# A change to a kernel

A Trainium2 kernel in raw Bass. Each change is traced through the code before it is run; then its result is given, and at the end why.

## The inputs

From the reference program:

~~~python
kernel_name = 'mk_conv_seq_d4_conv_nchw64_578b1a'
~~~

The reference program's inputs, by name, type and shape:

~~~text
x: float32 [4, 64, 64, 64]
L0_conv_dwh_w: float32 [64, 1, 3, 1]
L0_conv_dwh_b: float32 [64]
L0_conv_dww_w: float32 [64, 1, 1, 3]
L0_conv_dww_b: float32 [64]
L0_conv_conv_w: float32 [64, 64, 1, 1]
L0_conv_conv_b: float32 [64]
L0_conv_bn_g: float32 [64]
L0_conv_bn_b: float32 [64]
L0_conv_bn_m: float32 [64]
L0_conv_bn_v: float32 [64]
L0_conv_ln_g: float32 [64]
L0_conv_ln_b: float32 [64]
L0_conv_in_proj_w: float32 [256, 64]
L0_conv_convd_w: float32 [128, 1, 4]
L0_conv_convd_b: float32 [128]
L0_conv_x_proj_w: float32 [36, 128]
L0_conv_dt_proj_w: float32 [128, 4]
L0_conv_dt_proj_b: float32 [128]
L0_conv_A_log: float32 [128, 16]
L0_conv_Dp: float32 [128]
L0_conv_out_proj_w: float32 [64, 128]
L1_conv_hd_w: float32 [96, 64]
L1_conv_hm_in_w: float32 [384, 96]
L1_conv_hm_conv_w: float32 [192, 1, 4]
L1_conv_hm_conv_b: float32 [192]
L1_conv_hm_xproj_w: float32 [198, 192]
L1_conv_hm_dproj_w: float32 [192, 6]
L1_conv_hm_dproj_b: float32 [192]
L1_conv_hm_A_log: float32 [192, 96]
L1_conv_hm_D: float32 [192]
L1_conv_hm_out_w: float32 [96, 192]
L1_conv_hu_w: float32 [64, 96]
L1_conv_hn_gamma: float32 [64]
L1_conv_hn_beta: float32 [64]
L1_conv_hn_mean: float32 [64]
L1_conv_hn_var: float32 [64]
L1_conv_wd_w: float32 [96, 64]
L1_conv_wm_in_w: float32 [384, 96]
L1_conv_wm_conv_w: float32 [192, 1, 4]
L1_conv_wm_conv_b: float32 [192]
L1_conv_wm_xproj_w: float32 [198, 192]
L1_conv_wm_dproj_w: float32 [192, 6]
L1_conv_wm_dproj_b: float32 [192]
L1_conv_wm_A_log: float32 [192, 96]
L1_conv_wm_D: float32 [192]
L1_conv_wm_out_w: float32 [96, 192]
L1_conv_wu_w: float32 [64, 96]
L1_conv_wn_gamma: float32 [64]
L1_conv_wn_beta: float32 [64]
L1_conv_wn_mean: float32 [64]
L1_conv_wn_var: float32 [64]
L2_conv_w1: float32 [32, 64, 3, 3]
L2_conv_b1: float32 [32]
L2_conv_w2: float32 [9, 32, 1, 1]
L2_conv_b2: float32 [9]
L3_conv_in_proj_w: float32 [256, 64]
L3_conv_conv_w: float32 [128, 4]
L3_conv_conv_b: float32 [128]
L3_conv_x_proj_w: float32 [36, 128]
L3_conv_dt_proj_w: float32 [128, 4]
L3_conv_dt_proj_b: float32 [128]
L3_conv_A_log: float32 [128, 16]
L3_conv_D: float32 [128]
L3_conv_out_proj_w: float32 [64, 128]
L3_conv_proj_w: float32 [64, 64]
L3_conv_proj_b: float32 [64]
L3_conv_ln_g: float32 [64]
L3_conv_ln_b: float32 [64]
~~~

## The kernel

This version passes the check below. Parts that the changes do not touch are left out, as marked.

~~~python
from contextlib import ExitStack
import numpy as np
import concourse.bass as bass
from concourse import mybir
F32 = mybir.dt.float32
BF16 = mybir.dt.bfloat16
ALU = mybir.AluOpType
ACT = mybir.ActivationFunctionType
AX_X = mybir.AxisListType.X
B, C, H, W = 4, 64, 64, 64
L = H * W
NT = B * L
TOK = 512
ROWS = TOK // W
# ... lines 15 to 17 left out
HIST = 3
SLOT = HIST + TOK
PADR = 2 * H + 3
PADW = W + 2
# ... lines 22 to 24 left out
DX = 192
NX = 96
RX = 6
EX = 96
JB = DX // 64
SEQ = 64
NSEQ = TOK // SEQ
TB = 2 * SEQ
JQ = DX // 16
# ... lines 34 to 40 left out
        def sb(name, shape):
            return ctx.enter_context(nc.sbuf_tensor("a_" + name, shape, F32))
# ... lines 43 to 53 left out
        ident = sb("ident", [128, 128])
        scale = sb("scale", [128, 1])
# ... lines 56 to 70 left out
        s_img = [sem(f"a_image_loaded{n}") for n in range(4)]
# ... lines 72 to 79 left out
        CHUNKS = [(0, 0, 2 * ROWS + 1), (0, 2 * ROWS + 1, 5 * ROWS + 1), (0, 5 * ROWS + 1, H), (1, 0, H)]
# ... lines 81 to 228 left out
def phase_mamba(nc, sem, ident_in, tag, w, u_s, res_s, out_s, reset, final):
    with ExitStack() as ctx:
        def sb(name, shape, dtype=F32):
            return ctx.enter_context(nc.sbuf_tensor(tag + name, shape, dtype))
# ... lines 233 to 236 left out
        ident = sb("ident", [128, 128])
# ... lines 238 to 269 left out
        sp = sb("softplus", [D, TOK])
# ... lines 271 to 285 left out
        pf = ps("pf", [128, TOK])
# ... lines 287 to 289 left out
        py = ps("py", [128, 2, TOK])
# ... lines 291 to 306 left out
        s_res = [sem(tag + "residual0"), sem(tag + "residual1")]
        s_ready, s_done, s_out = sem(tag + "ready"), sem(tag + "tile_done"), sem(tag + "stored")
# ... lines 309 to 312 left out
        s_bb, s_cb, s_a, s_c = (sem(tag + n) for n in ("b_bcast", "c_bcast", "decay", "c_copied"))
        s_b, s_h, s_g, s_y = (sem(tag + n) for n in ("dbx", "states", "c_times_h", "y_added"))
        s_clear, s_sel = sem(tag + "sel_cleared"), sem(tag + "sel_made")
        s_st, s_yz, s_o = (sem(tag + n) for n in ("state_kept", "gated", "out_proj"))
# ... lines 317 to 325 left out
        with nc.Block() as block:
# ... lines 327 to 574 left out
            def _(pool):
                tt = nc.gpsimd.tensor_tensor
# ... lines 577 to 611 left out
            def _(pe):
# ... lines 613 to 644 left out
                def add(i, p, n):
# ... lines 646 to 696 left out
                for n in range(NS - LAG, NS):
                    add(TILES - 1, 1, n)
# ... lines 699 to 705 stand in the diff
        def ps(name, shape):
            return ctx.enter_context(nc.psum_tensor(tag + name, shape, F32))
        ident = sb("ident", [128, 128])
        tri = sb("tri", [128, TB])
        mask = sb("mask", [128, JB * TB])
# ... lines 711 to 742 left out
        pieces = sb("pieces", [128, 3, JB * TB], BF16)
        bct = sb("bct", [128, 2, 2 * 2 * NX])
        lt = sb("lt", [128, 2, 2 * JQ, TB], BF16)
        cbuf = sb("cbuf", [128, 2, 16, DX])
        rbuf = sb("rbuf", [128, 2, 16, DX])
# ... lines 748 to 757 stand in the diff
        pf = ps("pf", [128, 512])
        s_w, s_prep, s_wps, s_aexp, s_ac = (sem(tag + n) for n in ("weights", "prep_step", "weight_product", "a_exp", "a_step"))
        s_go, s_xt, s_pd = sem(tag + "prepared"), sem(tag + "input"), sem(tag + "pieces_stored")
        s_pad, s_clip, s_asel, s_dec = (sem(tag + n) for n in ("input_cleared", "a_clipped", "a_pieces", "decay_made"))
        s_lt = [sem(tag + "pieces_loaded0"), sem(tag + "pieces_loaded1")]
        s_ff, s_fe = sem(tag + "front_full"), sem(tag + "front_free")
        s_th, s_tz, s_act, s_ln, s_dt, s_sf, s_sfx = (sem(tag + n) for n in ("sig_x", "sig_z", "act_step", "log", "dt",
                                                                            "prefix", "suffix"))
        s_p1, s_rest, s_p2, s_pc = (sem(tag + n) for n in ("piece1", "piece_rest", "piece2", "piece3"))
        s_dx, s_dxt, s_e, s_c, s_r = (sem(tag + n) for n in ("dx", "dx_turned", "exponents", "c_made", "ratio_made"))
        s_x, s_z, s_wd, s_add, s_tr = (sem(tag + n) for n in ("products", "sums", "weighted", "added", "tree"))
# ... lines 769 to 775 stand in the diff
        TURNS = (NT2 - 2) // BODY
        TERM_S = (0, 0, 0, 1, 1, 1, 2, 2)
        TERM_A = (0, 1, 2, 0, 1, 2, 0, 1)
        Y_AT, O_AT, X_AT, DT_AT, BC_AT, Z_AT = 2, 3, 4, 5, 6, 7
        Y_SLOTS = {8: (0, 1), 9: (2, 3), 10: (4,), 11: (5,)}
# ... lines 781 to 791 stand in the diff
            return i >> bits if isinstance(i, int) else (i >> bits).with_bounds(min_val=0, max_val=1)
        def bodies(eng):
            yield 0, 0, 0, True, False
            with eng.Fori(0, TURNS) as m:
                for k in range(1, BODY + 1):
# ... lines 797 to 803 stand in the diff
        inT = raw[0:EX, 128:128 + 2 * DX]
        outw2 = raw[0:EX, 512:512 + 2 * DX].rearrange("e (j g d) -> e j g d", j=JB, g=2)
        upT = raw[0:EX, 1024:1024 + C]
        xpr2 = raw[0:RX, 1280:1280 + 2 * DX].rearrange("r (j g d) -> r j g d", j=JB, g=2)
        dtT = raw[0:RX, 1792:1792 + DX]
# ... lines 809 to 819 left out
        with nc.Block() as block:
            @block.sync
            def _(sp):
                def ld(dst, src):
                    sp.dma_start(dst, src).then_inc(s_w, 16)
                ld(ident[:], ident_in)
                for i in range(8):
                    ld(am[16 * i:16 * i + 16].rearrange("p (m n) -> p m n", n=NX),
                       w["alog"].rearrange("(m d) n -> d m n", d=16))
                for g in range(2):
                    q = slice(64 * g, 64 * g + 64)
                    ld(cols[q], w["cols"].rearrange("(j d) n -> d j n", j=JB))
# ... lines 832 to 838 stand in the diff
                        q = slice(64 * g, 64 * g + 64)
                        src = x_s[:, g * HT * TOK:(g + 1) * HT * TOK].rearrange("c (b h w) -> c b h w", b=2, w=W)
                        if vertical:
                            src = src[:, bass.ds(b2, 1), :, bass.ds(row, NSEQ)].squeeze(1)
                            dst = xt3[q, HIST:HIST + SEQ, half * NSEQ:(half + 1) * NSEQ]
                        else:
                            src = src[:, bass.ds(b2, 1), bass.ds(row, NSEQ), :].squeeze(1)
                            dst = xt3[q, half * NSEQ:(half + 1) * NSEQ, HIST:HIST + SEQ]
                        sp.dma_start(dst, src).then_inc(s_xt, 16)
# ... lines 848 to 870 stand in the diff
                v = nc.vector
                k = [0]
                def step(ins):
                    k[0] += 1
# ... lines 875 to 886 stand in the diff
                step(v.memset(consts[:], 1e-5))
# ... lines 888 to 916 left out
                for j in range(JB):
                    for g in range(2):
                        q = slice(64 * g, 64 * g + 64)
                        v.tensor_copy(wo[q, j, q], pz[q, 0, j * 64:j * 64 + 64])
                dve.wait_ge(s_aexp, 1)
# ... lines 922 to 928 stand in the diff
                    step(v.tensor_scalar(am, am, 5.0, None, ALU.min))
# ... lines 930 to 936 left out
                    v.scalar_tensor_tensor(asel, around, pick[:, 2:3], asel, ALU.mult, ALU.add).then_inc(s_asel, 1)
# ... lines 938 to 941 left out
                def make_xc(F, q):
                    dve.wait_ge(s_th, F + 1)
                    v.tensor_tensor(xc[:, q].rearrange("p j t -> p (j t)"), pf[:, 0:JB * TB], th[:],
                                    ALU.mult).then_inc(s_fe, 1)
                def prefix(F):
                    dve.wait_ge(s_dt, F + 1)
                    v.tensor_tensor_scan(sf[:], mask[:], dt[:], 0.0, ALU.mult, ALU.add).then_inc(s_sf, 1)
                def make_gate(F, q):
                    dve.wait_ge(s_tz, F + 1)
                    v.tensor_tensor(gate[:, q], pf[:, 0:JB * TB], th[:], ALU.mult).then_inc(s_fe, 1)
# ... lines 952 to 955 left out
                def product(T, par, P, bc_done):
# ... lines 957 to 960 left out
                    if P == 0:
                        dve.wait_ge(s_dxt, T + 1)
                        dve.wait_ge(s_fe, bc_done)
                    if P % 8 == 0:
                        dve.wait_ge(s_c, T * GRP + 3 * ch + 3)
# ... lines 966 to 971 left out
                    for m in range(2):
                        ins = v.scalar_tensor_tensor(
                            xr[:, P % 3, m * DX:(m + 1) * DX], cbuf[:, ch % 2, (n + m) % 16, :],
                            bct[:, par, g * 2 * NX + n + m:g * 2 * NX + n + m + 1], pdx[:, g * DX:(g + 1) * DX],
                            ALU.mult, ALU.mult)
                    ins.then_inc(s_x, 1)
                def dx_copy(F):
# ... lines 979 to 999 stand in the diff
                a_pieces()
# ... lines 1001 to 1035 left out
            def _(act):
# ... lines 1037 to 1066 left out
                def sig_z(f):
                    act.wait_ge(s_ff, f + 1)
                    a.activation(th[:], pf[:, 0:JB * TB], ACT.Sigmoid).then_inc(s_tz, 1)
                def parts(f):
                    act.wait_ge(s_ff, f + 1)
                    a.activation(ab[:], pf[:, 0:JB * TB], ACT.Abs).then_inc(s_act, 1)
                    a.activation(rl[:], pf[:, 0:JB * TB], ACT.Relu).then_inc(s_fe, 1)
# ... lines 1074 to 1078 left out
                def bc_copy(f, q):
                    act.wait_ge(s_ff, f + 1)
                    a.activation(bct[:, q], pf[:, 0:4 * NX], ACT.Copy).then_inc(s_fe, 1)
                def piece1(F):
                    act.wait_ge(s_sfx, F + 1)
                    if not (isinstance(F, int) and F == 0):
                        act.wait_ge(s_pd, F * 96)
                    a.activation(pieces[:, 0], sfx[:], ACT.Copy).then_inc(s_p1, 1)
                def piece2(F):
                    act.wait_ge(s_rest, F + 1)
                    a.activation(pieces[:, 1], rest[:], ACT.Copy).then_inc(s_p2, 1)
# ... lines 1090 to 1097 stand in the diff
                        a.activation(to[:], pf[:, 0:TB], ACT.Identity, bias=bsc[:, 1:2],
                                     scale=bsc[:, 0:1]).then_inc(s_fe, 1)
                def c_group(T, ch, j, free):
                    G = 3 * ch + j
                    if free:
                        act.wait_ge(s_z, T * PAIRS + 8 * ch - 8)
                    act.wait_ge(s_e, T * GRP + 2 * GRP + G + 1)
# ... lines 1105 to 1123 stand in the diff
                        act.wait_ge(s_fe, bc_done)
                    for P in mine[part:] if part == len(CUTS) - 1 else mine[part:part + 1]:
                        g, n, i = P // 48, (P % 48) * 2, SCALED.index(P)
                        if not start or i >= RING:
                            act.wait_ge(s_z, T * PAIRS + (SCALED[i - RING] + 1 if i >= RING else
                                                          SCALED[i - RING] + 1 - PAIRS))
                        for m in range(2):
                            ins = a.activation(tb[:, i % RING, m, :], tri[:], ACT.Copy,
                                               scale=bct[:, q, g * 2 * NX + n + m:g * 2 * NX + n + m + 1])
                        ins.then_inc(s_tb, 1)
                def r_group(T, ch, j, free):
                    G = 3 * ch + j
                    if free:
                        act.wait_ge(s_wd, T * PAIRS + 8 * ch - 6)
                    a.activation(rbuf[:, ch % 2, :, 64 * j:64 * j + 64].rearrange("p n (b d) -> p b n d", b=2),
                                 pe_e[:, G % 2 * 2:G % 2 * 2 + 2, :].rearrange("p b (n d) -> p b n d", d=32),
                                 ACT.Sigmoid, bias=R_BIAS, scale=-1.0).then_inc(s_r, 1)
# ... lines 1141 to 1150 left out
                for d in range(13, 16):
                    last = a.activation(decay[:, :, :, d], asel.rearrange("p (m n) -> p m n", n=NX), ACT.Identity,
                                        scale=low4[:, d:d + 1])
                last.then_inc(s_dec, 1)
                for j in range(2):
# ... lines 1156 to 1166 stand in the diff
                    for ch in range(12):
                        if ch == 11:
                            if last:
                                break
                            TT, nx, free, slot, ready = F, 0, True, q, base + BC_AT + 1
                        else:
                            TT, nx, free, slot, ready = T, ch + 1, not (first and ch == 0), par, None
                        fresh = first and ch == 0
# ... lines 1175 to 1182 left out
                        if not last:
# ... lines 1184 to 1186 left out
                                bc_copy(base + BC_AT, q)
                            if ch == 7:
# ... lines 1189 to 1195 stand in the diff
                            if ch == 3:
                                sig_x(base + X_AT)
# ... lines 1198 to 1205 left out
            def _(pool):
                tt = nc.gpsimd.tensor_tensor
                pool.wait_ge(s_go, 1)
                def steps(F):
                    pool.wait_ge(s_ln, F + 1)
                    tt(dt[:], rl[:], ab[:], ALU.subtract).then_inc(s_dt, 1)
# ... lines 1212 to 1222 left out
                def remainder(F):
                    pool.wait_ge(s_p1, F + 1)
                    tt(rest[:], sfx[:], pieces[:, 0], ALU.subtract).then_inc(s_rest, 1)
# ... lines 1226 to 1253 stand in the diff
                        pool.wait_ge(s_ff, T * 6 + Y_AT + 1)
                    tt(yb[:, :, g, :], sm[:, g, 0].rearrange("p (j d) -> p j d", j=JB),
                       sm[:, g, 1].rearrange("p (j d) -> p j d", j=JB), ALU.add).then_inc(s_add, 1)
# ... lines 1257 to 1261 left out
                for d in range(11, 13):
                    last = nc.gpsimd.tensor_scalar(decay[:, :, :, d], asel.rearrange("p (m n) -> p m n", n=NX),
                                                   low4[:, d:d + 1], None, ALU.mult)
                last.then_inc(s_dec, 1)
                for T, par, half, first, last in bodies(pool):
# ... lines 1267 to 1281 stand in the diff
                                make_dx(F, q)
                            if U == 26:
                                suffix(F)
                            if U == 29:
                                remainder(F)
# ... lines 1287 to 1293 stand in the diff
                pe.wait_ge(s_w, 16 * NW)
                t.matmul(pe_e[:, 0, 0:2 * DX], down2, inT, start=True, stop=True).then_inc(s_wps, 1)
                for kk in range(JB):
                    t.matmul(pe_e[:, 1 + kk, 0:DX], xpr2[:, kk].rearrange("r g d -> r (g d)"), dtT, start=True,
# ... lines 1298 to 1301 left out
                pe.wait_ge(s_go, 1)
                def front_bias(f, row):
                    if not (isinstance(f, int) and f == 0):
                        pe.wait_ge(s_fe, f)
# ... lines 1306 to 1335 left out
                def gate_proj(F, f, j):
                    if j == 0:
                        pe.wait_ge(s_fe, f)
# ... lines 1339 to 1346 left out
                def turn_dx(F, used):
                    pe.wait_ge(s_dx, F + 1)
                    if used is not None:
                        pe.wait_ge(s_x, used)
                    for j in range(JB):
                        mm = t.matmul(pdx[:, 0:2 * DX].rearrange("p (g e) -> p g e", g=2)[:, :, 64 * j:64 * j + 64],
                                      dx[:, j, :], ident[:].rearrange("p (g e) -> p g e", g=2), start=True, stop=True)
                    mm.then_inc(s_dxt, 1)
                def turn_y(T, q, f, k):
# ... lines 1356 to 1362 stand in the diff
                    else:
                        mm = t.matmul(dst, yb[:, j].rearrange("p g d -> p (g d)"), ident[:], start=False, stop=True)
                        if k == 2 * JB - 1:
                            mm.then_inc(s_ff, 1)
                def out_proj(f, j):
                    if j == 0:
                        pe.wait_ge(s_fe, f)
# ... lines 1370 to 1372 left out
                def fill(T, par, ch, j, b):
                    G = 3 * ch + j
                    if b == 0:
                        pe.wait_ge(s_r, T * GRP + G + 1)
                    g, n0 = ch // 6, ch % 6 * 16
                    for h in range(2):
                        m = j * 4 + 2 * b + h
                        dst = pe_e[:, G % 2 * 2 + b, :].rearrange("p (n d) -> p n d", d=32)[:, :, 16 * h:16 * h + 16]
                        mm = t.matmul(dst, lt[:, par, g * JQ + m, :], decay[:, m, n0:n0 + 16, :], start=True, stop=True)
                    if b == 1:
                        mm.then_inc(s_e, 1)
# ... lines 1384 to 1419 left out
                for T, par, half, first, last in bodies(pe):
                    F, q = T + 1, 1 - par
                    base = T * 6
                    for P in range(PAIRS):
                        ch, at = P // 8, P % 8
# ... lines 1425 to 1459 left out
                                gate_proj(F, base + Z_AT, P - 51)
                for k in range(2 * JB):
# ... lines 1462 to 1468 stand in the diff
        def ps(name, shape):
# ... lines 1470 to 1475 stand in the diff
        w2T = sb("w2T", [2 * MID, K9])
        w2 = sb("w2", [2 * MID, 2, K9])
# ... lines 1478 to 1486 left out
        sm = sb("sm", [128, BLK * 2])
# ... lines 1488 to 1498 left out
        s_w, s_prep, s_go = sem("f_weights"), sem("f_prep_step"), sem("f_prepared")
        s_h, s_h1, s_h2, s_l, s_lx = sem("f_conv1"), sem("f_biased"), sem("f_leaky"), sem("f_logits"), sem("f_shifted")
        s_d, s_ex, s_nw, s_t = sem("f_softmax_step"), sem("f_exp"), sem("f_weights_negated"), sem("f_transposed")
# ... lines 1502 to 1507 stand in the diff
            if isinstance(i, int):
                return i // TPB * (H + 1) + i % TPB * ROWS
            return (i >> 3).with_bounds(min_val=0, max_val=1) * (H + 1) + (i & 7) * ROWS
# ... lines 1511 to 1517 left out
            yield HT - 1, 1, (HT - 1) // 2, False, False
# ... lines 1519 to 1530 stand in the diff
                        i = m * 2 + p
                        sp.wait_ge(s_sum, i * (K9 - 1) + 2 * (K9 - 1))
                        for g in range(2):
                            q = slice(g * C, (g + 1) * C)
                            t = m * 2 + p + g * HT
                            sp.dma_start(x_s[:, bass.ds(t * TOK, TOK)], ot[q, p, :]).then_inc(s_out[p], 16)
# ... lines 1537 to 1540 left out
                sp.dma_start(slots_s[:, 0, 0:HIST], zero[:]).then_inc(s_edge, 16)
# ... lines 1542 to 1545 left out
            def _(dve):
                v = nc.vector
                k = [0]
                def step(ins):
# ... lines 1550 to 1555 stand in the diff
                v.memset(sel[:], 0.0)
# ... lines 1557 to 1573 left out
                def shifted(T):
                    dve.wait_ge(s_l, T + 1)
                    v.tensor_tensor(lg[:], pl[:, 0:BLK * 2 * K9].rearrange("p (m n) -> p m n", n=K9),
                                    b2r[:].unsqueeze(1).broadcast_to([128, BLK * 2, K9]), ALU.add).then_inc(s_d, 1)
# ... lines 1578 to 1591 left out
                def spread(T):
                    if not (isinstance(T, int) and T == 0):
                        dve.wait_ge(s_t, T)
                    v.tensor_scalar(lg[:, :, CENTER:CENTER + 1], lg[:, :, CENTER:CENTER + 1], 2.0, None,
                                    ALU.add).then_inc(s_nw, 1)
# ... lines 1597 to 1606 left out
                def product(T, n):
                    dve.wait_ge(s_wb, T * K9 + n + 1)
                    dve.wait_ge(s_sum, T * (K9 - 1) + max(n, 1))
                    v.tensor_tensor(pr[:, n, :].rearrange("p (r c) -> p r c", c=W),
                                    pw[:, n % 3, :].rearrange("p (r c) -> p r c", c=W),
                                    acc[:, bass.ds(row(T) + n // 3, ROWS), n % 3:n % 3 + W], ALU.mult).then_inc(s_pr, 1)
# ... lines 1613 to 1615 left out
                spread(0)
# ... lines 1617 to 1622 stand in the diff
                        if more and n == 1:
# ... lines 1624 to 1634 left out
            def _(act):
                a = nc.scalar
                act.wait_ge(s_w, 16 * NW)
                act.wait_ge(s_go, 1)
                def biased(T):
# ... lines 1640 to 1642 left out
                    a.activation(h1[:], ph[0:2 * MID, :], ACT.Identity, bias=b1[:]).then_inc(s_h1, 1)
# ... lines 1644 to 1668 left out
            def _(pool):
                tt = nc.gpsimd.tensor_tensor
# ... lines 1671 to 1680 left out
            def _(pe):
# ... lines 1682 to 1707 left out
                def spread(T, p, n):
                    if n == 0:
                        pe.wait_ge(s_wt, T + 1)
                    if n >= 3 or not (isinstance(T, int) and T == 0):
# ... lines 1712 to 1723 stand in the diff
                        spread(T, p, n)
# ... lines 1725 to 1731 left out
def build(nc, ins, out):
    seq_s = nc.dram_tensor("seq_s", [C, NT], F32).ap()
    hn_s = nc.dram_tensor("hn_s", [C, TILES + 1, SLOT], F32).ap()
    first_s = nc.dram_tensor("first_s", [C, NT], F32).ap()
# ... lines 1736 to 1741 stand in the diff
    def run(phase, *args, **kw):
        with nc.cleanup_on_exit():
# ... lines 1744 to 1753 stand in the diff
    def cc(*xs):
        return np.ascontiguousarray(np.concatenate([x.reshape(x.shape[0], -1) for x in xs], axis=1))
    t = np.ascontiguousarray
    out = {"x": t(a["x"].transpose(1, 0, 2, 3).reshape(C, NT)), "ident": np.eye(128, dtype=np.float32)}
# ... lines 1758 to 1795 left out
def kernel(**inputs):
# ... lines 1797 to 1799 left out
    arrays, ins = {}, {}
    for name, a in layouts(inputs).items():
        arrays[f"in_{name}"] = a
        ins[name] = nc.dram_tensor(f"in_{name}", a.shape, mybir.dt.from_np(a.dtype), kind="ExternalInput").ap()
# ... lines 1804 to 1808 left out
~~~

## The check

Each version is built for the chip and then run in the instruction-level simulator with its race detector on. The run must end, and the outputs must be finite and agree with the reference within bounds. A version can fail by a data race, a semaphore race, a deadlock, NaN or inf, wrong values, a read of memory that it has not written, or a refusal by the build. The simulator fills memory that was never written with NaN and refuses most reads of bytes that still belong to an earlier tile.

## Change 1, to the kernel above

~~~diff
--- before.py
+++ after.py
@@ -699,7 +699,7 @@
                 out_proj(TILES - 1, 1)
                 if final:
                     variance(TILES - 1, 1)
-def phase_axis(nc, sem, ident_in, tag, w, x_s, pd_s, acc, vertical):
+def phase_axis(nc, sem, ident_in, tag, w, x_s, pd_s, acc_s, vertical):
     with ExitStack() as ctx:
         def sb(name, shape, dtype=F32):
             return ctx.enter_context(nc.sbuf_tensor(tag + name, shape, dtype))
@@ -748,10 +748,16 @@
         xr = sb("xr", [128, 3, 2 * DX])
         wr = sb("wr", [128, 3, 4, DX])
         sm = sb("sm", [128, 2, 4, DX])
-        tb = sb("tb", [128, 4, 2, TB])
+        held = sb("held", [128, 2, 8, DX])
+        sent = sb("sent", [128, 2, 8, DX])
+        tb = sb("tb", [128, 6, 2, TB])
         yb = sb("yb", [128, JB, 2, 64])
         yz = th[:].rearrange("p (j t) -> p j t", j=JB)
-        to = sb("to", [128, TB])
+        if vertical:
+            stage = sb("stage", [128, H, 16])
+        else:
+            to = sb("to", [128, TB])
+            image = sb("image", [128, 2, TB])
         pe_e = ps("pe_e", [128, 4, 512])
         pz = ps("pz", [128, 2, 512])
         pdx = ps("pdx", [128, 512])
@@ -769,7 +775,9 @@
         s_r0, s_res = sem(tag + "residual_step"), sem(tag + "residual")
         s_xs = sem(tag + "columns_copied")
         s_tb = sem(tag + "scaled_triangle")
-        s_cb, s_xo, s_dxs = sem(tag + "c_times_b"), sem(tag + "other_products"), sem(tag + "dx_copied")
+        s_xo, s_dxs = sem(tag + "other_products"), sem(tag + "dx_copied")
+        s_da = sem(tag + "block_accumulated")
+        s_img, s_st = sem(tag + "image_loaded"), sem(tag + "image_stored")
         PAIRS, GRP, UN = 96, 36, 24
         NT2 = NT // (2 * TB)
         BODY = 6
@@ -781,11 +789,23 @@
         X_SLOTS = {20: (0,), 21: (1,), 22: (2,), 23: (3,), 24: (4, 5), 25: (6, 7), 26: (8,), 27: (9,), 28: (10,), 29: (11,)}
         DT_SLOTS = {33: (0, 1), 34: (2,), 35: (3,), 36: (4,), 37: (5,), 38: (6,), 39: (7,), 40: (8,)}
         BC_SLOTS = {44: (0,), 45: (1,), 46: (2,), 47: (3,), 48: (4, 5)}
-        OTHER = [P for P in range(PAIRS) if P % 8 == 7 or P % 16 == 11]
-        WIDE = [P for P in range(PAIRS) if P % 8 in (1, 5) or P % 16 == 3 or P in (26, 74)]
-        SCALED = WIDE
-        NS2, RING = len(SCALED), 4
+        OTHER = [P for P in range(PAIRS) if P % 8 in (3, 7) or P % 16 == 13]
+        WIDE = [P for P in range(PAIRS) if P % 2 == 1 and P not in OTHER]
+        SCALED = [P for P in range(PAIRS) if P % 2 == 1]
+        NS2, RING = len(SCALED), 6
         OWN = PAIRS - len(OTHER)
+        SENT = (0, 2, 4, 6, 8)
+        KEPT = [u for u in range(UN) if u // 2 not in SENT]
+        LATE = KEPT[-2]
+        ADD_NO, NA = {}, 0
+        for u in KEPT[1:]:
+            NA += 1
+            ADD_NO[u] = NA
+            if u == LATE:
+                NA += 2
+                HELD_NO = NA
+        NA += 1
+        ND = len(SENT) - 1
         def own(P):
             return sum(1 for k in range(P) if k not in OTHER)
         def upper(i, bits):
@@ -797,7 +817,7 @@
                     yield m * BODY + k, k % 2, m * (BODY // 2) + (k + 1) // 2, False, False
             for T in range(TURNS * BODY + 1, NT2):
                 yield T, T % 2, (T + 1) // 2, False, T == NT2 - 1
-        CUTS = (0, 1)
+        CUTS = (0, 1, 2)
         raw = cbuf[:].rearrange("p a n d -> p (a n d)")
         raw2 = rbuf[:].rearrange("p a n d -> p (a n d)")
         down2 = raw[0:EX, 0:128]
@@ -832,7 +852,9 @@
                     ld(bn[q], w["bn"])
                     ld(brow[:, :, q], w["rows"].rearrange("r (j d) -> j r d", j=JB))
                 def place(tile):
-                    return (0, 0) if isinstance(tile, int) else (sp.snap(upper(tile, 3)), sp.snap((tile & 7) * NSEQ))
+                    if isinstance(tile, int):
+                        return tile >> 3, (tile & 7) * NSEQ
+                    return sp.snap(upper(tile, 3)), sp.snap((tile & 7) * NSEQ)
                 def load_x(at, half):
                     b2, row = at
                     for g in range(2):
@@ -848,23 +870,60 @@
                 sp.wait_ge(s_pad, 1)
                 load_x(place(0), 0)
                 sp.wait_ge(s_go, 1)
-                with sp.Fori(0, NT2 // 8) as m:
+                def val(x):
+                    return x if isinstance(x, int) else sp.snap(x)
+                def store_columns(G):
+                    sp.wait_ge(s_fe, val(G * 24 + 4 * 6 + O_AT + 1))
+                    ring = G % 2 * 8 if isinstance(G, int) else sp.snap((G & 1) * 8)
+                    cols4 = acc_s.rearrange("p (b h w) -> p b h w", b=2, w=W)
+                    sp.dma_start(cols4[:, bass.ds(val(upper(G, 3)), 1), :, bass.ds(val((G & 7) * 8), 8)].squeeze(1),
+                                 stage[:, :, bass.ds(ring, 8)]).then_inc(s_st, 16)
+                def load_image(T, p):
+                    if not (isinstance(T, int) and T < 2):
+                        sp.wait_ge(s_st, val(T * 16 - 16))
+                    sp.dma_start(image[:, p, :], acc_s[:, bass.ds(val(T * TB), TB)]).then_inc(s_img, 16)
+                def store_image(T, p):
+                    sp.wait_ge(s_res, val(T + 2))
+                    sp.dma_start(acc_s[:, bass.ds(val(T * TB), TB)], image[:, p, :]).then_inc(s_st, 16)
+                def feed(m, k):
+                    F = m * 8 + k
+                    made, stored, used = val(F + 1), val(F * 96 + 96), val(F * GRP + GRP)
+                    sp.wait_ge(s_pc, made)
+                    for g in range(2):
+                        for i in range(3):
+                            sp.dma_start(pd_s[i, g * DX:(g + 1) * DX, :].rearrange("(j d) t -> d j t", j=JB),
+                                         pieces[64 * g:64 * g + 64, i].rearrange("p (j t) -> p j t", j=JB)
+                                         ).then_inc(s_pd, 16)
+                    if k in (2, 6):
+                        load_x(place(m * 2 + 1 if k == 2 else (m * 2 + 2) & 15), 1 if k == 2 else 0)
+                    sp.wait_ge(s_pd, stored)
+                    sp.wait_ge(s_e, used)
+                    for i in range(8):
+                        sp.dma_start(lt[16 * i:16 * i + 16, k % 2],
+                                     pd_s[TERM_S[i]].rearrange("(m d) t -> d m t", d=16)).then_inc(s_lt[k % 2], 16)
+                    if vertical:
+                        if k == 5:
+                            store_columns(m * 2)
+                        if k == 1 and not isinstance(m, int):
+                            store_columns(m * 2 - 1)
+                    else:
+                        if not (isinstance(F, int) and F < 2):
+                            store_image(F - 2, k % 2)
+                        if not (isinstance(F, int) and F < 1):
+                            load_image(F - 1, 1 - k % 2)
+                for k in range(8):
+                    feed(0, k)
+                with sp.Fori(0, NT2 // 8 - 1) as m:
                     for k in range(8):
-                        F = m * 8 + k
-                        made, stored, used = sp.snap(F + 1), sp.snap(F * 96 + 96), sp.snap(F * GRP + GRP)
-                        sp.wait_ge(s_pc, made)
-                        for g in range(2):
-                            for i in range(3):
-                                sp.dma_start(pd_s[i, g * DX:(g + 1) * DX, :].rearrange("(j d) t -> d j t", j=JB),
-                                             pieces[64 * g:64 * g + 64, i].rearrange("p (j t) -> p j t", j=JB)
-                                             ).then_inc(s_pd, 16)
-                        if k in (2, 6):
-                            load_x(place(m * 2 + 1 if k == 2 else (m * 2 + 2) & 15), 1 if k == 2 else 0)
-                        sp.wait_ge(s_pd, stored)
-                        sp.wait_ge(s_e, used)
-                        for i in range(8):
-                            sp.dma_start(lt[16 * i:16 * i + 16, k % 2],
-                                         pd_s[TERM_S[i]].rearrange("(m d) t -> d m t", d=16)).then_inc(s_lt[k % 2], 16)
+                        feed(m + 1, k)
+                if vertical:
+                    store_columns(NT2 // 4 - 1)
+                    sp.wait_ge(s_st, 16 * (NT2 // 4 + 2))
+                else:
+                    store_image(NT2 - 2, 0)
+                    load_image(NT2 - 1, 1)
+                    store_image(NT2 - 1, 1)
+                    sp.wait_ge(s_st, 16 * NT2)
                 sp.wait_ge(s_xt, 32 * (NT2 // 4 + 1))
             @block.vector
             def _(dve):
@@ -875,12 +934,6 @@
                     ins.then_inc(s_prep, 1)
                     dve.wait_ge(s_prep, k[0])
                 v.memset(xt[:], 0.0).then_inc(s_pad, 1)
-                if vertical:
-                    for r in (0, H + 1, 2 * H + 2):
-                        v.memset(acc[:, r, :], 0.0)
-                    for c in (0, W + 1):
-                        for r in (1, H + 2):
-                            v.memset(acc[:, r:r + H, c], 0.0)
                 for big in (inw, inz, wdt, wbc, wo):
                     v.memset(big[:], 0.0)
                 v.memset(mask[:], 1.0)
@@ -922,7 +975,8 @@
                 step(v.tensor_tensor(bsc[:, 0:1], bsc[:, 3:4], bn[:, 0:1], ALU.mult))
                 step(v.tensor_tensor(bsc[:, 2:3], bn[:, 2:3], bsc[:, 0:1], ALU.mult))
                 step(v.tensor_tensor(bsc[:, 1:2], bn[:, 1:2], bsc[:, 2:3], ALU.subtract))
-                for m, (s, n) in enumerate([(s_r, 2), (s_wd, 2), (s_add, UN), (s_res, 1), (s_e, 2 * GRP), (s_go, 1)]):
+                primed = [(s_r, 2), (s_wd, 2), (s_add, NA), (s_st, 32) if vertical else (s_res, 1), (s_e, 2 * GRP), (s_go, 1)]
+                for m, (s, n) in enumerate(primed):
                     v.memset(mark[:, m:m + 1], 0.0).then_inc(s, n)
                 def a_pieces():
                     dve.wait_ge(s_aexp, 2)
@@ -979,21 +1033,43 @@
                     if not (isinstance(F, int) and F == 0):
                         dve.wait_ge(s_xo, F * len(OTHER))
                     v.tensor_copy(dxs[:].rearrange("p g d -> p (g d)"), pdx[:, 0:2 * DX]).then_inc(s_dxs, 1)
+                def place(g, u, at):
+                    if u in KEPT:
+                        i = KEPT.index(u)
+                        return sm[:, g, at, :] if i == 0 else wr[:, i % 3, at, :]
+                    k, at = SENT.index(u // 2), u % 2 * 4 + at
+                    return held[:, g, at, :] if k == 0 else sent[:, k % 2, at, :]
+                def room(T, g, u):
+                    done = T * 2 * NA + g * NA
+                    if u in KEPT:
+                        i = KEPT.index(u)
+                        if i == 0:
+                            dve.wait_ge(s_add, done)
+                        elif i > 3:
+                            dve.wait_ge(s_add, done + NA + ADD_NO[KEPT[i - 3]])
+                        else:
+                            before = max(n for n in range(1, len(KEPT)) if n % 3 == i % 3)
+                            dve.wait_ge(s_add, done + ADD_NO[KEPT[before]])
+                        return
+                    k, first = SENT.index(u // 2), isinstance(T, int) and T == 0
+                    if u % 2 == 1:
+                        return
+                    if k == 0:
+                        if not first:
+                            dve.wait_ge(s_add, done - NA + HELD_NO)
+                    elif not (first and g == 0 and k < 3):
+                        dve.wait_ge(s_da, T * 32 * ND + (g * ND + k - 2) * 16)
                 def weighted(T, par, P):
                     g, n = P // 48, (P % 48) * 2
                     ch, u = P // 8, (P % 48) // 2
                     if P % 8 == 0:
                         dve.wait_ge(s_r, T * GRP + 3 * ch + 5)
-                    if P % 2 == 0:
-                        held = {0: 0, 1: UN - 2, 2: UN - 1, 3: UN - 1}.get(u, UN + u - 3)
-                        if not (isinstance(T, int) and T == 0 and g == 0 and u == 0):
-                            dve.wait_ge(s_add, T * 2 * UN + g * UN + held)
+                    if P % 2 == 0 and not (isinstance(T, int) and T == 0 and g == 0 and u == KEPT[0]):
+                        room(T, g, u)
                     dve.wait_ge(s_z, T * PAIRS + P + 1)
                     for m in range(2):
-                        at = (P % 2) * 2 + m
-                        dst = sm[:, g, at, :] if u == 0 else wr[:, u % 3, at, :]
                         ins = v.scalar_tensor_tensor(
-                            dst, pz[:, P % 2, m * DX:(m + 1) * DX],
+                            place(g, u, (P % 2) * 2 + m), pz[:, P % 2, m * DX:(m + 1) * DX],
                             bct[:, par, g * 2 * NX + NX + n + m:g * 2 * NX + NX + n + m + 1],
                             rbuf[:, ch % 2, (n + m) % 16, :], ALU.mult, ALU.mult)
                     ins.then_inc(s_wd, 1)
@@ -1090,8 +1166,9 @@
                 def out(T, f):
                     act.wait_ge(s_ff, f + 1)
                     if vertical:
-                        rows = acc[:, bass.ds(1 + upper(T, 5) * (H + 1), H), bass.ds(1 + (T & 31) * 2, 2)]
-                        a.activation(rows.rearrange("p h w -> p w h"), pf[:, 0:TB].rearrange("p (w h) -> p w h", h=H),
+                        act.wait_ge(s_st, (T >> 2) * 16 + 16)
+                        a.activation(stage[:, :, bass.ds((T & 7) * 2, 2)].rearrange("p h w -> p w h"),
+                                     pf[:, 0:TB].rearrange("p (w h) -> p w h", h=H),
                                      ACT.Identity, bias=bsc[:, 1:2], scale=bsc[:, 0:1]).then_inc(s_fe, 1)
                     else:
                         act.wait_ge(s_res, T + 1)
@@ -1105,19 +1182,6 @@
                     a.activation(cbuf[:, ch % 2, :, 64 * j:64 * j + 64].rearrange("p n (b d) -> p b n d", b=2),
                                  pe_e[:, G % 2 * 2:G % 2 * 2 + 2, :].rearrange("p b (n d) -> p b n d", d=32),
                                  ACT.Sigmoid, bias=C_BIAS).then_inc(s_c, 1)
-                def scale_c(T, q, ch, bc_done):
-                    for P in OTHER:
-                        if P // 8 != ch:
-                            continue
-                        g, n = P // 48, (P % 48) * 2
-                        act.wait_ge(s_c, T * GRP + 3 * ch + 3)
-                        if bc_done is not None:
-                            act.wait_ge(s_fe, bc_done)
-                        for m in range(2):
-                            c = cbuf[:, ch % 2, (n + m) % 16, :]
-                            ins = a.activation(c, c, ACT.Identity,
-                                               scale=bct[:, q, g * 2 * NX + n + m:g * 2 * NX + n + m + 1])
-                        ins.then_inc(s_cb, 1)
                 def triangles(T, q, ch, part, bc_done, start=False):
                     mine = [P for P in SCALED if P // 8 == ch]
                     if part == 0 and bc_done is not None:
@@ -1156,11 +1220,11 @@
                     c_group(0, 0, j, False)
                 for j in range(2):
                     r_group(0, 0, j, False)
-                for part in CUTS:
+                for part in CUTS[0:2]:
                     triangles(0, 0, 0, part, 3, True)
                 c_group(0, 0, 2, False)
                 r_group(0, 0, 2, False)
-                scale_c(0, 0, 0, 3)
+                triangles(0, 0, 0, 2, None, True)
                 for T, par, half, first, last in bodies(act):
                     F, q = T + 1, 1 - par
                     base = T * 6
@@ -1189,7 +1253,7 @@
                                 piece1(F)
                         c_group(TT, nx, 2, False)
                         r_group(TT, nx, 2, False)
-                        scale_c(TT, slot, nx, ready)
+                        triangles(TT, slot, nx, 2, None, fresh)
                         if not last:
                             if ch == 0 and vertical:
                                 columns(F, 4 if first else base + 2)
@@ -1226,28 +1290,41 @@
                 def piece3(F):
                     pool.wait_ge(s_p2, F + 1)
                     tt(pieces[:, 2], rest[:], pieces[:, 1], ALU.subtract).then_inc(s_pc, 1)
-                def residual(T, f):
+                def residual(T, p, f):
                     slot = (T & 7) * 2
                     pool.wait_ge(s_fe, f + 1)
                     to3 = to[:].rearrange("p (s l) -> p s l", l=SEQ)
                     tt(to3, to3, xt3[:, bass.ds(slot, 2), HIST:HIST + SEQ], ALU.add).then_inc(s_r0, 1)
                     pool.wait_ge(s_r0, T + 1)
-                    image = acc[:, bass.ds(1 + upper(T, 5) * (H + 1) + (T & 31) * 2, 2), 1:1 + W]
-                    tt(image, image, to3, ALU.add).then_inc(s_res, 1)
+                    pool.wait_ge(s_img, T * 16 + 16)
+                    tt(image[:, p, :], image[:, p, :], to[:], ALU.add).then_inc(s_res, 1)
                 def add(T, g, u):
+                    i = KEPT.index(u)
                     pool.wait_ge(s_wd, T * PAIRS + g * 48 + 2 * u + 4)
-                    if u > 1:
-                        pool.wait_ge(s_add, T * 2 * UN + g * UN + UN + u - 1)
-                    tt(sm[:, g], sm[:, g], wr[:, u % 3], ALU.add).then_inc(s_add, 1)
+                    if i > 1:
+                        pool.wait_ge(s_add, T * 2 * NA + g * NA + NA + ADD_NO[u] - 1)
+                    tt(sm[:, g], sm[:, g], wr[:, i % 3], ALU.add).then_inc(s_add, 1)
+                def send(T, g, k):
+                    pool.wait_ge(s_wd, T * PAIRS + g * 48 + 4 * SENT[k] + 6)
+                    if k > 1:
+                        pool.wait_ge(s_da, T * 32 * ND + (g * ND + k - 1) * 16)
+                    nc.gpsimd.dma_start(held[:, g].rearrange("p a d -> p (a d)"),
+                                        sent[:, k % 2].rearrange("p a d -> p (a d)"),
+                                        accum_op=ALU.add).then_inc(s_da, 16)
+                def add_held(T, g):
+                    pool.wait_ge(s_da, T * 32 * ND + (g + 1) * ND * 16)
+                    for n in range(2):
+                        pool.wait_ge(s_add, T * 2 * NA + g * NA + NA + HELD_NO - 2 + n)
+                        tt(sm[:, g], sm[:, g], held[:, g, 4 * n:4 * n + 4], ALU.add).then_inc(s_add, 1)
                 def product(T, P):
                     g, n, ch = P // 48, (P % 48) * 2, P // 8
                     if P == OTHER[0]:
                         pool.wait_ge(s_dxs, T + 1)
-                    pool.wait_ge(s_cb, T * len(OTHER) + OTHER.index(P) + 1)
+                    pool.wait_ge(s_c, T * GRP + 3 * ch + 3)
                     c2 = cbuf[:, ch % 2, n % 16:n % 16 + 2, :]
                     tt(c2, c2, dxs[:, g:g + 1, :].broadcast_to([128, 2, DX]), ALU.mult).then_inc(s_xo, 1)
                 def tree(T, g):
-                    pool.wait_ge(s_add, T * 2 * UN + g * UN + 2 * UN - 1)
+                    pool.wait_ge(s_add, T * 2 * NA + g * NA + 2 * NA - 1)
                     tt(sm[:, g, 0:2], sm[:, g, 0:2], sm[:, g, 2:4], ALU.add).then_inc(s_tr, 1)
                     pool.wait_ge(s_tr, T * 2 + g + 1)
                     if not (isinstance(T, int) and T == 0):
@@ -1267,15 +1344,19 @@
                     F, q = T + 1, 1 - par
                     for U in range(48):
                         g, u = U // UN, U % UN
-                        if u > 0:
+                        if u in KEPT[1:]:
                             add(T, g, u)
+                        if u % 2 == 1 and u // 2 in SENT[1:]:
+                            send(T, g, SENT.index(u // 2))
                         for P in OTHER:
                             if (P - 7) // 2 == U:
                                 product(T, P)
+                        if u == LATE:
+                            add_held(T, g)
                         if u == UN - 1:
                             tree(T, g)
                         if U == 10 and not first and not vertical:
-                            residual(T - 1, T * 6 + O_AT)
+                            residual(T - 1, 1 - par, T * 6 + O_AT)
                         if not last:
                             if U == 24:
                                 steps(F)
@@ -1287,7 +1368,7 @@
                             if U == 31:
                                 piece3(F)
                 if not vertical:
-                    residual(NT2 - 1, (NT2 - 1) * 6 + X_AT + 1)
+                    residual(NT2 - 1, 1, (NT2 - 1) * 6 + X_AT + 1)
             @block.tensor
             def _(pe):
                 t = nc.tensor
@@ -1356,7 +1437,7 @@
                     j = k // 2
                     if k == 0:
                         pe.wait_ge(s_fe, f)
-                        pe.wait_ge(s_add, T * 2 * UN + 3 * UN)
+                        pe.wait_ge(s_add, T * 2 * NA + 3 * NA)
                     dst = pf[:, j * TB:(j + 1) * TB]
                     if k % 2 == 0:
                         t.matmul(dst, diag_d[:, j, :], xc[:, q, j, :], start=True, stop=False)
@@ -1462,7 +1543,7 @@
                     turn_y(NT2 - 1, 1, (NT2 - 1) * 6 + X_AT, k)
                 for j in range(JB):
                     out_proj((NT2 - 1) * 6 + X_AT + 1, j)
-def phase_filter(nc, sem, ident_in, w, acc, x_s, slots_s):
+def phase_filter(nc, sem, ident_in, w, acc_s, x_s, slots_s):
     with ExitStack() as ctx:
         def sb(name, shape, dtype=F32):
             return ctx.enter_context(nc.sbuf_tensor("f_" + name, shape, dtype))
@@ -1470,6 +1551,7 @@
             return ctx.enter_context(nc.psum_tensor("f_" + name, shape, F32))
         MID, K9, BLK, REP = C // 2, 9, TOK // 128, 32
         CENTER = K9 // 2
+        acc = sb("acc", [128, PADR, PADW])
         ident = sb("ident", [128, 128])
         w1T = sb("w1T", [128, K9, MID])
         w1 = sb("w1", [128, K9, 2, MID])
@@ -1502,6 +1584,8 @@
         s_hi, s_rest, s_mid, s_wt = sem("f_high"), sem("f_rest"), sem("f_middle"), sem("f_weights_split")
         s_wb, s_pr, s_sum = sem("f_weight_bcast"), sem("f_product"), sem("f_summed")
         s_out, s_edge = [sem("f_stored0"), sem("f_stored1")], sem("f_edge_stored")
+        s_img = [sem(f"f_image_loaded{n}") for n in range(3)]
+        CHUNKS = [(0, 0, 2 * ROWS + 1), (0, 2 * ROWS + 1, H), (1, 0, H)]
         NW = 1 + 2 * 3 + 1
         OUTS = 6
         def row(i):
@@ -1519,12 +1603,20 @@
         with nc.Block() as block:
             @block.sync
             def _(sp):
+                image = acc_s.rearrange("p (b h w) -> p b h w", b=2, w=W)
+                def load_rows(n):
+                    b2, lo, hi = CHUNKS[n]
+                    r = 1 + b2 * (H + 1)
+                    sp.dma_start(acc[:, r + lo:r + hi, 1:1 + W], image[:, b2, lo:hi, :]).then_inc(s_img[n], 16)
+                load_rows(0)
                 sp.dma_start(ident[:], ident_in).then_inc(s_w, 16)
                 for g in range(2):
                     sp.dma_start(w1T[g * C:(g + 1) * C], w["w1T"]).then_inc(s_w, 16)
                     sp.dma_start(w2T[g * MID:(g + 1) * MID], w["w2T"]).then_inc(s_w, 16)
                     sp.dma_start(b1[g * MID:(g + 1) * MID], w["b1"]).then_inc(s_w, 16)
                 sp.dma_start(b2r[:], w["b2"].partition_broadcast(128)).then_inc(s_w, 16)
+                load_rows(1)
+                load_rows(2)
                 sp.wait_ge(s_go, 1)
                 with sp.Fori(0, HT // 2) as m:
                     for p in range(2):
@@ -1550,6 +1642,11 @@
                     k[0] += 1
                     ins.then_inc(s_prep, 1)
                     dve.wait_ge(s_prep, k[0])
+                for r in (0, H + 1, 2 * H + 2):
+                    v.memset(acc[:, r, :], 0.0)
+                for c in (0, W + 1):
+                    for r in (1, H + 2):
+                        v.memset(acc[:, r:r + H, c], 0.0)
                 v.memset(w1[:], 0.0)
                 v.memset(zero[:], 0.0)
                 v.memset(nw[:], 0.0)
@@ -1617,6 +1714,8 @@
                 leaky(1)
                 remainder(0, 0)
                 low(0, 0)
+                for n in range(3):
+                    dve.wait_ge(s_img[n], 16)
                 for T, p, half, more, behind in tiles(dve):
                     for n in range(K9):
                         product(T, n)
@@ -1712,12 +1811,15 @@
                         pe.wait_ge(s_pr, T * K9 + n - 2)
                     t.matmul(pw[:, n % 3, :], sel[:, n].rearrange("p g c -> p (g c)"), wt[:, p, :], start=True,
                              stop=True).then_inc(s_wb, 1)
+                pe.wait_ge(s_img[0], 16)
                 for n in range(K9):
                     conv(0, n)
                 logits(0)
                 for n in range(K9):
                     conv(1, n)
                 turned(0)
+                for n in (1, 2):
+                    pe.wait_ge(s_img[n], 16)
                 TAPS = ((0,), (1,), (2, 3), (4, 5), (6,), (7,), (8,), (), ())
                 for T, p, half, more, behind in tiles(pe):
                     for n in range(K9):
@@ -1736,6 +1838,7 @@
     filt_s = nc.dram_tensor("filt_s", [C, NT], F32).ap()
     slots_s = nc.dram_tensor("slots_s", [C, TILES + 1, SLOT], F32).ap()
     pieces_s = nc.dram_tensor("pieces_s", [3, 2 * DX, TB], BF16).ap()
+    acc_s = nc.dram_tensor("acc_s", [2 * C, 2 * L], F32).ap()
     ident = ins["ident"]
     def part(prefix):
         return {k[len(prefix):]: v for k, v in ins.items() if k.startswith(prefix)}
@@ -1744,10 +1847,9 @@
             phase(nc, lambda name: nc.alloc_semaphore(name=name), *args, **kw)
     run(phase_conv_norm, ident, ins, ins["x"], seq_s, hn_s)
     run(phase_mamba, ident, "m0_", part("M0_"), hn_s, seq_s, first_s, reset=True, final=False)
-    with nc.sbuf_tensor("acc", [128, PADR, PADW], F32) as acc:
-        run(phase_axis, ident, "h_", part("H_"), first_s, pieces_s, acc, vertical=True)
-        run(phase_axis, ident, "w_", part("W_"), first_s, pieces_s, acc, vertical=False)
-        run(phase_filter, ident, part("F_"), acc, filt_s, slots_s)
+    run(phase_axis, ident, "h_", part("H_"), first_s, pieces_s, acc_s, vertical=True)
+    run(phase_axis, ident, "w_", part("W_"), first_s, pieces_s, acc_s, vertical=False)
+    run(phase_filter, ident, part("F_"), acc_s, filt_s, slots_s)
     run(phase_mamba, ident, "m3_", part("M3_"), slots_s, filt_s, out, reset=False, final=True)
 def layouts(inputs):
     a = {k: np.asarray(v) for k, v in inputs.items()}
~~~

### Trace

1. Hunks in order.
 - `phase_axis` takes DRAM `acc_s` in place of SBUF `acc`.
 - New tiles `held`, `sent` [128,2,8,DX] and `stage` or `image`; `tb` grows to 6 slots.
 - `s_cb` goes; `s_da`, `s_img`, `s_st` come.
 - `OTHER`, `WIDE`, `SCALED`, `RING` are redrawn; `SENT`, `KEPT`, `ADD_NO`, `NA`, `HELD_NO`, `ND` are new; `CUTS` has three parts.
 - Sync gets `feed`, `store_columns`, `load_image`, `store_image`.
 - Vector loses the `acc` memsets, changes `primed`, and gains `place` and `room`.
 - Scalar writes `stage`, loses `scale_c`, and gains a third triangle part.
 - Pool gets `send` and `add_held`; `add`, `tree`, `product`, `residual` change.
 - PE `turn_y` waits with `NA`.
 - The filter phase allocates its own `acc`, loads it in three chunks, and zeroes the border. `build` adds `acc_s`.

2. Space. `acc` took 131*66*4 = 34584 bytes per partition across both axis phases. Added there are 12288 + 12288 + 2048 for `held`, `sent`, `tb`, plus 4096 for `stage` less 512 for `to`, or 1024 for `image`. The axis phases shrink, and the filter phase keeps the same `acc`. Space closes.

3. Constants. `KEPT` is 2,3,6,7,10,11,14,15,18,19,20,21,22,23, and `LATE` is 22. `ADD_NO` runs 3→1, 6→2, ... 21→11, 22→12. Then `NA` becomes 14, `HELD_NO` is 14, 23→15, and `NA` ends at 16. Pool makes 13 kept adds, 2 held adds and one tree output per g, which is 16. The prime of 16 and the tree's wait for +31 agree.

4. Could `wr` be overwritten early? With B = 2T+g, i=1 waits for 16B+15, the previous block's u=23; i=3 waits for 16B+12, its u=22; i=4 waits for 16B+16+1, this block's u=3. Each is the last reader of that slot. `sm` at i=0 waits for 16B, the end of block B-2. No overlap remains.

5. Accumulating DMAs. The DMA engine page of the Trainium skill requires earlier accesses of an accumulate's bytes to be awaited. `send` for k>1 waits `T * 32 * ND + (g * ND + k - 1) * 16`, and `add_held` drains all four, so one is in flight at a time. The wait `4 * SENT[k] + 6` covers the pairs of u and u+1 plus the prime of 2. Reuse of `sent` at k=1 waits for 64B-16, the previous block's third DMA from the same slot; at k=3 it waits for 64B+16. `held` waits for 16B-16+14, the second held add of block B-2. Issuing an accumulate from gpsimd is the legal path. All ordered.

6. Vertical storage. NT2 = 16384/256 = 64. `stage` holds eight tiles. `out` at T=0 needs 16, at T=4 needs 32 (both primed), and at T=8 needs 48, which is store 0 landed. Group 0 is stored at F=5 after T=3's output. Last wait: 16*(16+2). In the horizontal phase, `load_image(2)` needs `s_st` 16, store 0, and `residual` waits for `s_img` T*16+16. The chains hold.

7. Filter. Border memsets and chunk loads write disjoint elements. PE waits for `s_img[0]` before conv, and for the others before the loop; Vector waits for all three. The ordering of the border against PE rests on `s_go`, whose lines are left out.

8. The new `OTHER`: `P % 8 in (3, 7) or P % 16 == 13` gives 3,7,11,13,15,19,..., five per 16 and 30 in all. The old list began at 7. Does every one get its Pool product? The unchanged loop reads `for U in range(48):` and `if (P - 7) // 2 == U: product(T, P)`. P=7 gives 0, P=11 gives 2, P=13 gives 3, P=15 gives 4, P=95 gives 44. P=3 gives (3-7)//2 = -2, which no U equals. The whole Pool tile loop is printed between the diff and its context, and no other call of `product` shows in it.

9. Consequences for counts. Only 29 products per tile increment `s_xo`. `dx_copy` on Vector has `dve.wait_ge(s_xo, F * len(OTHER))`, which is 30 at F=1. Could another increment supply the thirtieth? The printed increment of `s_xo` is in `product` only, and Pool's next-tile products depend on new work: `product(1, 7)` needs tile 1's `s_c`, and at U=0 it waits only for that, T*GRP+3 = 39.

10. Step 9 leaves one escape to test: `product(1, 7)` could be reached if tile 0 finishes on Pool. Pool first needs `add` and `tree` of tile 0, hence `s_wd` through P=95, hence `s_z` through P=95. PE's sums for pair 95 consume the other product; the PE wait line is left out, but counting by `OTHER.index(P) + 1` as the removed `s_cb` wait did would ask for 30 and receive 29. Pool then waits for `s_wd`, Vector for `s_z`, PE for `s_xo`: a closed cycle at the end of tile 0. Pair 3 would meanwhile be let through by P=7's increment and use an unmultiplied `cbuf`.

11. A second effect: `if P == OTHER[0]: pool.wait_ge(s_dxs, T + 1)` now belongs to P=3, so that wait is never issued. `product(0, 7)` reads `dxs` after only `s_c` ≥ 3. The Vector copy into `dxs` may be unordered with that read. Whether another chain orders it lies in the prologue lines left out, so this race is possible rather than shown.

12. Weighing. The send/held scheme, the image storage and the filter loads all count out. The omitted product for P=3 is certain on every schedule and leaves `s_xo` one short per tile, so a stall near the end of the first tile is forecast. A data race on `dxs` is the runner-up.

Verdict before the run: it deadlocks (chance of passing: 4 in 100).

### Result

The version read memory that it had not written, or went out of bounds.

~~~text
RuntimeError: Attempt to read data for sbuf tensor h_dxs (id: 102) accessed memory that's potentially conflicting with
  - m0_cv (line 232, 
~~~

## Trying a fix

Steps 8 and 11 found it: `h_dxs`, whose bytes still belong to `m0_cv` (the message is cut there), is read without the `s_dxs` wait tied to `OTHER[0]`, now 3. Pool must issue pair 3 first; clamping the slot to `U` 0 supplies wait, product and thirtieth `s_xo`.

~~~diff
--- before.py
+++ after.py
@@ -1350,5 +1350,5 @@
                             send(T, g, SENT.index(u // 2))
                         for P in OTHER:
-                            if (P - 7) // 2 == U:
+                            if max(P - 7, 0) // 2 == U:
                                 product(T, P)
                         if u == LATE:
~~~

Pair 3 now runs at `U` 0 ahead of pair 7, so `s_dxs` is awaited before `dxs` is read, and 30 products match `len(OTHER)`. Other pairs keep their slots, and no space is added. The stop came early, so later faults may be hidden. That is the chief risk. Chance of passing: 58 in 100.

The patched version deadlocked.

~~~text
DeadlockException: Deadlock detected!
simulate(): machine quiescent with 5 timeline(s) still parked — deadlock:
  The program has branches, so an instruction said to be still to come may never run.
  Core 0: SP is stuck at I-5662 (DMACopy, kernel.py:879): h_front_free (Sem115) is 384 and must be >= 388. Everything found on this core that adds to it has run; DVE I-12536 (TensorTensor, kernel.py:1008) is the last in program order.
  Core 0: PL is stuck at I-29680 (EventSemaphore, just before kernel.py:1846): barrier_Pool_Activation_PE_DVE_SP_gather (Sem96) is 3 and must be >= 4. SP I-29677 (Drain, just after kernel.py:879) would add 1, but comes 3 instructions after I-5662, where SP is stuck; 28 more instructions would add to it.
[cut]
~~~

### A second try, on top of the first

The first fault is gone; one that it hid shows. SP is stuck at `h_front_free`, 384 against 388. `store_columns(NT2 // 4 - 1)` asks G = 15 for 15*24 + 24 + 3 + 1 = 388, a slot in a tile 64 that does not exist. After tile 63 `turn_y` takes slot 63*6 + `X_AT` = 382 and `out_proj` slot 383, so the last output raises `s_fe` to 384. The closing store needs that count. Each store now also awaits its predecessors on `s_st`; in `load_image` the wait is then redundant. The message is cut.

~~~diff
--- before.py
+++ after.py
@@ -874,5 +874,7 @@
                     return x if isinstance(x, int) else sp.snap(x)
                 def store_columns(G):
-                    sp.wait_ge(s_fe, val(G * 24 + 4 * 6 + O_AT + 1))
+                    last = isinstance(G, int) and G == NT2 // 4 - 1
+                    sp.wait_ge(s_fe, (NT2 - 1) * 6 + X_AT + 2 if last else val(G * 24 + 4 * 6 + O_AT + 1))
+                    sp.wait_ge(s_st, val(G * 16 + 32))
                     ring = G % 2 * 8 if isinstance(G, int) else sp.snap((G & 1) * 8)
                     cols4 = acc_s.rearrange("p (b h w) -> p b h w", b=2, w=W)
@@ -880,8 +882,8 @@
                                  stage[:, :, bass.ds(ring, 8)]).then_inc(s_st, 16)
                 def load_image(T, p):
-                    if not (isinstance(T, int) and T < 2):
-                        sp.wait_ge(s_st, val(T * 16 - 16))
                     sp.dma_start(image[:, p, :], acc_s[:, bass.ds(val(T * TB), TB)]).then_inc(s_img, 16)
                 def store_image(T, p):
+                    if not (isinstance(T, int) and T == 0):
+                        sp.wait_ge(s_st, val(T * 16))
                     sp.wait_ge(s_res, val(T + 2))
                     sp.dma_start(acc_s[:, bass.ds(val(T * TB), TB)], image[:, p, :]).then_inc(s_st, 16)
~~~

The closing column store now asks for 384, which the last `out` supplies. The new `s_st` waits count only stores already issued, plus the prime of 32 in the vertical phase, so they cannot close a cycle. `load_image(T)` still follows the landing of store T-2, through `store_image(T - 1)`. The horizontal phase and the filter loads have not yet run; a fault there, or wrong values, is the remaining risk. Chance of passing: 66 in 100.

The patched version passed the check.

The run confirms the repair as a whole: it cures both faults, and the change keeps all 30 pairs of `OTHER`. It was not run on a chip. The count of 384 is borne out by the run passing where 388 hung. The passing run does not prove that the `s_st` waits are needed.

## Why change 1 failed

Two rules decide the runs. The first is in the code: `dxs` must be written before it is read, and `product` awaits the copy only for `OTHER[0]`. Before the change the list began at 7, a pair that the loop issues, so the wait came ahead of every read.

The second is that a wait must not ask for more than the program's increments can reach. `store_columns` counts to an output slot in the tile after its group. The last group has no such tile; its final output comes from the calls after PE's tile loop. Before the change `out` wrote `acc` directly and no column store needed that count.

A chip would be harmed by the first fault (not run): the engines run unsynchronised unless a semaphore orders them, as the Trainium skill's architecture overview says, so stale `dxs` can enter the products.

The trace in hindsight. Steps 8 and 11 found the first cause, but step 11 left it "possible rather than shown" and step 12 put the stall first because it was certain. The stall lies at the end of tile 0, while the unguarded read is Pool's first action in the tile loop. `product(T, P)` printed its whole wait list, which showed that pair 7 waits only for `s_c`; only the prologue lines left out could still have ordered it. On first use the missing wait also means unwritten memory, a different class from the data race named as runner-up.

The missing thirtieth `s_xo` increment is real in the printed lines, but the run stopped before it.

Step 6 said "The chains hold" without computing the wait of the last `store_columns`, and step 12's "all count out" is false for the same reason: the second run hung there. Step 6 also did not ask whether two stores could be in flight on `s_st` at once. With two in flight, the count of 48 in `out`, or of 16 in `load_image(2)`, could be made up of part of each store, so its reading of either count as store 0 landed rests on the answer.

To carry over. When a list that also keys a one-time wait is redrawn, run its new first element through the unchanged loop that issues it. If the loop skips that element, the wait vanishes for every later one. Compute the last call of a counted wait too: the tile whose count it borrows may not exist.
